# A change to a kernel

A Trainium2 kernel in Tile for eight cores. Each change is traced through the code before it is run; then its result is given, and at the end why.

## The inputs

From the reference program:

~~~python
kernel_name = 'mk_sandwich_d1_jaxref_r4_f5bb2b'
~~~

The reference program's inputs, by name, type and shape, before any split over the cores:

~~~text
L0_attn_x: bfloat16 [8, 512, 256]
L0_attn_Wqk_t: bfloat16 [256, 256]
L0_attn_Wv_t: bfloat16 [256, 256]
L0_attn_Wo_t: bfloat16 [256, 256]
L0_attn_tau_t: bfloat16 [16, 1, 1]
L0_attn_Wqk_c: bfloat16 [256, 256]
L0_attn_Wv_c: bfloat16 [256, 256]
L0_attn_Wo_c: bfloat16 [256, 256]
L0_attn_tau_c: bfloat16 [8, 1, 1]
L0_attn_ln1_w: bfloat16 [256]
L0_attn_ln1_b: bfloat16 [256]
L0_attn_ln2_w: bfloat16 [256]
L0_attn_ln2_b: bfloat16 [256]
L0_attn_gamma1: bfloat16 [256]
L0_attn_gamma2: bfloat16 [256]
L0_ffn_w_router: bfloat16 [256, 8]
L0_ffn_w1: bfloat16 [8, 256, 1024]
L0_ffn_b1: bfloat16 [8, 1024]
L0_ffn_w2: bfloat16 [8, 1024, 256]
L0_ffn_b2: bfloat16 [8, 256]
~~~

## The kernel

This version passes the check below. Parts that the changes do not touch are left out, as marked.

~~~python
import concourse.bass as bass
from concourse import mybir
from concourse.libnrt import TRN2_NUM_CORES_PER_NODE as NODE
from concourse.libnrt import PhysicalAddress, get_dma_mask_from_physical, logical_to_physical_core_id
BF = mybir.dt.bfloat16
F = mybir.dt.float32
U32 = mybir.dt.uint32
I16 = mybir.dt.int16
I32 = mybir.dt.int32
ET = mybir.EngineType
A = mybir.AluOpType
AF = mybir.ActivationFunctionType
X = mybir.AxisListType.X
EPS = 1e-5
NSB = 8
WHY = "counts of this core's 512 tokens, bounded by construction"
def phys(logical, node):
    return logical_to_physical_core_id(logical, node, trn_type="TRN2")
def mask(src, dst, node):
    return get_dma_mask_from_physical(phys(src, node), phys(dst, node))
def input_shard_spec():
    return {"L0_attn_x": (("core_a", "core_b", "hbm"), None, None)}
def kernel(tc, ins, outs):
    nc = tc.nc
    def behind(inst, prev):
        tc.add_manual_dep(inst.ins, prev.ins.name, mybir.DependencyInfo(mybir.DependencyClass.NoSync, mybir.DependencyReason.DATA))
    with tc.tile_pool(name="cp", bufs=1) as cp, tc.tile_pool(name="sp", bufs=2) as sp:
        ap_cm = tc.tile_pool(name="ap", bufs=2)
        wp = ap_cm.__enter__()
        pp_cm = tc.tile_pool(name="pp", bufs=1, space=bass.MemoryType.PSUM)
        pp = pp_cm.__enter__()
        n_ps = [0]
        def big(dt=F):
            n_ps[0] += 1
            return pp.tile([128, 1024 if dt == F else 2048], dt, name=f"big{n_ps[0]}", tag="big", bufs=2)
        def one(tag, dt=F):
            n_ps[0] += 1
            return pp.tile([128, 512 if dt == F else 1024], dt, name=f"{tag}{n_ps[0]}", tag=tag, bufs=3 if tag == "sb" else 1)
        def sm(dt=F):
            return one("sb", dt)
        x = cp.tile([128, 4, 256], BF, name="x")
# ... lines 42 to 44 left out
        rows1 = cp.tile([4, 128], BF, name="rows1")
        rows = cp.tile([84, 128], BF, name="rows")
        tau_b = cp.tile([128, 16], BF, name="tau_b")
        def loadw(name, dst):
            nc.sync.dma_start(out=dst, in_=ins[name].rearrange("(k p) e -> p k e", p=128))
        def loadrow(dst, name):
            nc.sync.dma_start(out=dst, in_=ins[name].rearrange("(k p) -> k p", p=128))
        wt = wp.tile([128, 2, 512], BF, name="wt", bufs=1)
# ... lines 53 to 57 left out
        wr = cp.tile([128, 2, 8], BF, name="wr")
        loadw("L0_ffn_w_router", wr[:])
        gam = wp.tile([128, 2, 256], BF, name="gam", bufs=1)
        nc.sync.dma_start(out=gam[:, 0, :], in_=ins["L0_attn_gamma1"][:].partition_broadcast(128))
        wo_t = wp.tile([128, 2, 264], BF, name="wo_t", bufs=1)
        loadw("L0_attn_Wo_t", wo_t[:, :, 0:256])
        nc.sync.dma_start(out=gam[:, 1, :], in_=ins["L0_attn_gamma2"][:].partition_broadcast(128))
        wo_c = wp.tile([128, 2, 264], BF, name="wo_c", bufs=1)
        loadw("L0_attn_Wo_c", wo_c[:, :, 0:256])
        tauc_b = cp.tile([128, 8], BF, name="tauc_b")
        nc.sync.dma_start(out=tauc_b[:], in_=ins["L0_attn_tau_c"].rearrange("h a b -> (a b h)").partition_broadcast(128))
# ... lines 69 to 72 left out
        wqk_c = wp.tile([128, 2, 256], BF, name="wqk_c", bufs=1)
        loadw("L0_attn_Wqk_c", wqk_c[:])
        wv_c = wp.tile([128, 2, 256], BF, name="wv_c", bufs=1)
        loadw("L0_attn_Wv_c", wv_c[:])
        w1 = cp.tile([128, 8, 2, 1024], BF, name="w1")
        w2 = cp.tile([128, 8, 8, 256], BF, name="w2")
# ... lines 79 to 81 left out
        ident = cp.tile([128, 128], BF, name="ident")
        epst = cp.tile([128, 1], F, name="epst")
        eps2 = cp.tile([128, 1], F, name="eps2")
        wrm = wp.tile([128, 512], BF, name="wrm", bufs=1)
        qA = wp.tile([128, 4, 16, 32], BF, name="qA", bufs=1)
        qB = wp.tile([128, 4, 16, 32], BF, name="qB", bufs=1)
        V = wp.tile([128, 4, 16, 17], BF, name="V", bufs=1)
        onesF = wp.tile([128, 128], F, name="onesF", bufs=1)
        cmask = wp.tile([128, 128], F, name="cmask", bufs=1)
        iota8 = cp.tile([128, 4, 8], F, name="iota8")
        utri = cp.tile([128, 128], BF, name="utri")
        onesB = cp.tile([128, 128], BF, name="onesB")
        iota1 = cp.tile([128, 512], I16, name="iota1")
        every = cp.tile([128, 8, 4, 256], BF, name="every")
        xg = cp.tile([128, 2, 2, 1024], BF, name="xg")
        yeb = [cp.tile([128, 2, 1024], BF, name=f"ye{i}") for i in range(2)]
        mv0 = cp.tile([128, 4, 2], F, name="mv0")
        r0 = cp.tile([128, 4, 1], F, name="r0")
        r1 = cp.tile([128, 4, 1], F, name="r1")
        nm1 = cp.tile([128, 4, 1], F, name="nm1")
        st16 = cp.tile([128, 16], F, name="st16")
        vec1 = cp.tile([128, 4], F, name="vec1")
        vec = cp.tile([128, 84], F, name="vec")
        xh = wp.tile([128, 4, 256], BF, name="xh", bufs=1)
        xT = wp.tile([128, 2, 512], BF, name="xT", bufs=1)
        lnT = wp.tile([128, 2, 512], BF, name="lnT", bufs=1)
        sq_ = wp.tile([128, 4, 16, 16], F, name="sq_", bufs=1)
        q2 = cp.tile([128, 4, 16], F, name="q2")
        rem = cp.tile([128, 4, 16], F, name="rem")
        aT = wp.tile([128, 4, 512], BF, name="aT", bufs=1)
        bT = wp.tile([128, 4, 512], BF, name="bT", bufs=1)
        y0h = wp.tile([128, 4, 256], BF, name="y0h", bufs=1)
        y0l = wp.tile([128, 4, 256], BF, name="y0l", bufs=1)
        Xc = cp.tile([128, 4, 8], F, name="Xc")
        XR = cp.tile([128, 4, 8], F, name="XR")
        csb = cp.tile([128, 8], F, name="csb")
        tauc = cp.tile([128, 2], F, name="tauc")
        att = wp.tile([128, 4, 256], BF, name="att", bufs=1)
        attT = wp.tile([128, 2, 512], BF, name="attT", bufs=1)
        Yb = []
        def Yv(t, n=256):
            return Yb[t // 2][:, (t % 2) * 512 : (t % 2) * 512 + n]
        def tsl(t):
            return slice(t * 128, t * 128 + 128)
        with tc.manual_schedule(engines={ET.PE, ET.DVE, ET.Activation, ET.Pool}):
            nc.scalar.preload_act_table_set("natural_log_exp_and_others")
            nc.vector.memset(wrm[:], 0.0)
            nc.gpsimd.memset(ident[:], 1.0)
            nc.gpsimd.affine_select(out=ident[:], in_=ident[:], compare_op=A.is_equal, fill=0.0, base=0,
                                    pattern=[[-1, 128]], channel_multiplier=1)
            nc.gpsimd.memset(epst[:], EPS)
            nc.gpsimd.memset(eps2[:], EPS * EPS)
            nc.vector.memset(qA[:, :, :, 16:32], 0.0)
            nc.vector.memset(qA[:, :, :, 19:22], -0.5)
            nc.vector.memset(V[:, :, :, 16:17], 1.0)
            nc.gpsimd.memset(qB[:, :, :, 16:32], 0.0)
            nc.gpsimd.memset(qB[:, :, :, 16:19], -0.5)
            scr = big()
            def warm0(n, cols=512):
                for _ in range(n):
                    nc.tensor.matmul(scr[:, 0:cols], lhsT=wrm[:, 0:128], rhs=wrm[:, 0:cols], start=True, stop=True)
            def xTt(t):
                for k in range(2):
                    nc.tensor.transpose(xps[:, k * 512 + t * 128 : k * 512 + t * 128 + 128], x[:, t, k * 128 : k * 128 + 128], ident[:])
            warm0(5)
            xps = one("sb", BF)
            sts = [sp.tile([128, 6], F, name="st", tag="st", bufs=4) for _ in range(4)]
            for t in range(5):
                if t < 4:
                    nc.vector.bn_stats(out=sts[t][:], in_=x[:, t, :])
                if t > 0:
                    nc.vector.bn_aggr(out=mv0[:, t - 1, :], in_=sts[t - 1][:])
                if t == 2:
                    nc.vector.tensor_scalar(out=st16[:], in0=tau_b[:], scalar1=-0.25, scalar2=1e-30, op0=A.mult, op1=A.max)
                if t == 3:
                    nc.vector.scalar_tensor_tensor(out=st16[:], in0=tau_b[:], scalar=0.25, in1=st16[:], op0=A.mult, op1=A.max)
            nc.scalar.activation(st16[:], st16[:], AF.Ln)
            nc.scalar.activation(st16[:], st16[:], AF.Exp, scale=0.5)
            for t in range(4):
                xTt(t)
                if t < 3:
                    warm0(1)
            nc.scalar.activation(r1[:], mv0[:, :, 1:2], AF.Ln, bias=eps2[:], scale=1.0 + EPS)
            nc.scalar.activation(r1[:], r1[:], AF.Exp, scale=-0.5)
            nc.vector.scalar_tensor_tensor(out=nm1[:], in0=mv0[:, :, 0:1], scalar=-1.0, in1=r1[:], op0=A.mult, op1=A.mult)
            vps = one("sb", BF)
            nc.tensor.transpose(vps[:, 0:4], rows1[:], ident[0:4, 0:4])
            warm0(2)
            for k in range(2):
                wv_ = wt[:, k, 0:256].rearrange("p (h d) -> p h d", d=16)
                nc.gpsimd.tensor_tensor(out=wv_, in0=wv_, in1=st16[:].unsqueeze(2).to_broadcast([128, 16, 16]), op=A.mult)
            for t in (0, 2, 3):
                nc.vector.tensor_scalar(out=xh[:, t, :], in0=x[:, t, :], scalar1=r1[:, t, :], scalar2=nm1[:, t, :],
                                        op0=A.mult, op1=A.add)
            nc.scalar.activation(xh[:, 1, :], x[:, 1, :], AF.Identity, scale=r1[:, 1, :], bias=nm1[:, 1, :])
            nc.vector.tensor_copy(out=vec1[:], in_=vps[:, 0:4])
            lps = [one("sb", BF), one("sb", BF)]
            for h in range(2):
# ... lines 180 to 184 left out
                nc.vector.tensor_scalar(out=lnT[:, 0, hs], in0=lps[h][:, 0:256], scalar1=vec1[:, 0:1],
                                        scalar2=vec1[:, 2:3], op0=A.mult, op1=A.add)
                nc.scalar.activation(lnT[:, 1, hs], lps[h][:, 256:512], AF.Identity, scale=vec1[:, 1:2],
                                     bias=vec1[:, 3:4])
# ... lines 189 to 192 left out
            def proj(ps, w, n):
                for t in range(4):
                    for k in range(2):
                        nc.tensor.matmul(ps[:, t * n : t * n + n], lhsT=lnT[:, k, t * 128 : t * 128 + 128], rhs=w[:, k, :],
                                         start=k == 0, stop=k == 1)
            pjt = {}
            def pq(g):
                return pjt[g].rearrange("p (t h d) -> p t h d", t=4, d=16)
            def projq(g):
                proj(pjt[g], wt[:, :, 64 * g : 64 * g + 64], 64)
            def hsl(g):
                return slice(4 * g, 4 * g + 4)
            def qsum(g):
                nc.vector.reduce_sum(out=q2[:, :, hsl(g)], in_=sq_[:, :, hsl(g), :], axis=X)
            def qsplit(g, n=1):
                hs = slice(4 * g, 4 * g + 4 * n)
                def col(q, i):
                    return q[:, :, hs, i : i + 1].rearrange("p t h o -> p t (h o)")
                nc.vector.tensor_copy(out=col(qA, 16), in_=q2[:, :, hs])
                nc.vector.tensor_copy(out=col(qB, 19), in_=q2[:, :, hs])
                nc.vector.tensor_tensor(out=rem[:, :, hs], in0=q2[:, :, hs], in1=col(qA, 16), op=A.subtract)
                nc.vector.tensor_tensor(out=col(qA, 17), in0=q2[:, :, hs], in1=col(qA, 16), op=A.subtract)
                nc.vector.tensor_tensor(out=col(qB, 20), in0=q2[:, :, hs], in1=col(qA, 16), op=A.subtract)
                nc.vector.tensor_tensor(out=col(qA, 18), in0=rem[:, :, hs], in1=col(qA, 17), op=A.subtract)
                nc.vector.tensor_tensor(out=col(qB, 21), in0=rem[:, :, hs], in1=col(qA, 17), op=A.subtract)
            def abT(g, act):
                ps = [one("sb", BF), one("sb", BF)]
                for j, src in enumerate((qA, qB)):
                    for t in range(4):
                        nc.tensor.transpose(ps[j][:, t * 128 : t * 128 + 128],
                                            src[:, t, 4 * g : 4 * g + 4, :].rearrange("p h d -> p (h d)"), ident[:])
                nc.vector.tensor_copy(out=aT[:, g, :], in_=ps[0][:, 0:512])
                if act:
                    nc.scalar.copy(out=bT[:, g, 256:512], in_=ps[1][:, 256:512])
                    nc.vector.tensor_copy(out=bT[:, g, 0:256], in_=ps[1][:, 0:256])
                else:
                    nc.vector.tensor_copy(out=bT[:, g, :], in_=ps[1][:, 0:512])
            for g in range(2):
                pjt[g] = one("sb")[:, 0:256]
                projq(g)
            nc.scalar.copy(out=qA[:, :, hsl(0), 0:16], in_=pq(0))
            nc.scalar.activation(sq_[:, :, hsl(0), :], qA[:, :, hsl(0), 0:16], AF.Square)
            nc.vector.tensor_copy(out=qB[:, :, hsl(0), 0:16], in_=pq(0))
            vp = big()
            proj(vp, wt[:, :, 256:512], 256)
            pj = one("sa")
            for g in (2, 3):
                pjt[g] = pj[:, 256 * (g - 2) : 256 * (g - 2) + 256]
                projq(g)
            nc.vector.tensor_copy(out=qA[:, :, hsl(1), 0:16], in_=pq(1))
            qsum(0)
            qsplit(0)
            for t in range(4):
                nc.scalar.copy(out=V[:, t, :, 0:16], in_=vp[:, t * 256 : t * 256 + 256].rearrange("p (h d) -> p h d", d=16))
            nc.scalar.activation(r0[:], mv0[:, :, 1:2], AF.Ln, bias=epst[:])
            nc.scalar.activation(r0[:], r0[:], AF.Exp, scale=-0.5)
            warm0(2)
            abT(0, True)
            for g in (2, 3):
                nc.vector.tensor_copy(out=qA[:, :, hsl(g), 0:16], in_=pq(g))
            nc.gpsimd.memset(onesB[:], 1.0)
            def sqp(g):
                nc.gpsimd.tensor_tensor(out=sq_[:, :, hsl(g), :], in0=qA[:, :, hsl(g), 0:16], in1=qA[:, :, hsl(g), 0:16], op=A.mult)
            sqp(1)
            for k in range(2):
                nc.gpsimd.tensor_tensor(out=wo_t[:, k, 0:256], in0=wo_t[:, k, 0:256], in1=gam[:, 0, :], op=A.mult)
            sqp(2)
            sqp(3)
            for k in range(2):
                nc.gpsimd.tensor_tensor(out=wo_c[:, k, 0:256], in0=wo_c[:, k, 0:256], in1=gam[:, 1, :], op=A.mult)
            NU = 24
            PS, E = {}, {}
            def S(u):
                pr_, n = divmod(u, 3)
                g = pr_ // 2
                ps = big()
                PS[u] = ps
                for i in range(2):
                    p = 32 * (2 * (pr_ % 2) + i)
                    for jb, o, c0 in (((2, 0, 256),), ((0, 0, 0),), ((1, 0, 128), (3, 384, 384)))[n]:
                        w = 512 - c0
                        nc.tensor.matmul(ps[:, 512 * i + o : 512 * i + o + w], lhsT=aT[p : p + 32, g, jb * 128 : jb * 128 + 128],
                                         rhs=bT[p : p + 32, g, c0:512], start=True, stop=True)
            def ex(u):
                w = 512 if u % 3 else 256
                E[u] = wp.tile([128, 2, w], BF, name="E", tag=f"E{w}", bufs=6 if u % 3 else 3)
                nc.scalar.activation(E[u][:], PS[u][:].rearrange("p (i n) -> p i n", i=2)[:, :, 0:w], AF.Exp, scale=2.0)
            def up(pr_, i, jb, ib):
                n, o = ((1, 128 * ib), (2, 128 * ib - 128), (0, 128 * ib - 256), (2, 384))[jb]
                return E[3 * pr_ + n][:, i, o : o + 128]
            lowb = {}
            def T(u):
                pr_, n = divmod(u, 3)
                blocks = [(i, a, b) for i in range(2) for a, b in (((2, 3),), ((0, 1), (0, 2), (0, 3)), ((1, 2), (1, 3)))[n]]
                ps = one("sb", BF)
                w = len(blocks) * 128
                Lt = wp.tile([128, w], BF, name="Lt", tag=f"L{w}", bufs=3)
                for q, (i, a, b) in enumerate(blocks):
                    nc.tensor.transpose(ps[:, q * 128 : q * 128 + 128], up(pr_, i, a, b), ident[:])
                    lowb[pr_, i, b, a] = Lt[:, q * 128 : q * 128 + 128]
                nc.vector.tensor_copy(out=Lt[:], in_=ps[:, 0:w])
            avt = {}
            def AV(pr_):
                g, hp = divmod(pr_, 2)
                if hp == 0:
                    avt[g] = one("sa")
                avv = avt[g][:, 0:272].rearrange("p (t h d) -> p t h d", t=4, h=4)
                for i in range(2):
                    for ib in range(4):
                        for jb in range(4):
                            e = up(pr_, i, jb, ib) if jb <= ib else lowb[pr_, i, jb, ib]
                            nc.tensor.matmul(avv[:, ib, 2 * hp + i, :], lhsT=e, rhs=V[:, jb, 2 * pr_ + i, :],
                                             start=jb == 0, stop=jb == 3)
                av = avv[:, :, 2 * hp : 2 * hp + 2, :]
                rc = wp.tile([128, 4, 2, 1], F, name="rc", tag="rc")
                nc.vector.reciprocal(out=rc[:], in_=av[:, :, :, 16:17])
                c0 = g * 64 + hp * 32
                nc.vector.tensor_tensor(out=att[:, :, c0 : c0 + 32].rearrange("p t (h d) -> p t h d", h=2),
                                        in0=av[:, :, :, 0:16], in1=rc[:].to_broadcast([128, 4, 2, 16]), op=A.mult)
            def attT_(k):
                ps = one("sb", BF)
                for t in range(4):
                    nc.tensor.transpose(ps[:, tsl(t)], att[:, t, k * 128 : k * 128 + 128], ident[:])
                if k == 0:
                    nc.vector.tensor_copy(out=attT[:, 0, :], in_=ps[:, 0:512])
                else:
                    nc.vector.tensor_copy(out=attT[:, k, 0:256], in_=ps[:, 0:256])
                    nc.scalar.copy(out=attT[:, k, 256:512], in_=ps[:, 256:512])
            def ypre(h):
                Yb.append(big())
                for t in (2 * h, 2 * h + 1):
                    nc.tensor.matmul(Yv(t), lhsT=ident[:], rhs=y0h[:, t, :], start=True, stop=False, skip_group_check=True)
                    nc.tensor.matmul(Yv(t), lhsT=ident[:], rhs=y0l[:, t, :], start=False, stop=False, skip_group_check=True)
                    nc.tensor.matmul(Yv(t, 264), lhsT=attT[:, 0, tsl(t)], rhs=wo_t[:, 0, :], start=False, stop=False, skip_group_check=True)
            def chain(g, n=1):
                for q in range(g, g + n):
                    nc.vector.tensor_copy(out=qB[:, :, hsl(q), 0:16], in_=qA[:, :, hsl(q), 0:16])
                    qsum(q)
                qsplit(g, n)
            def residual():
                y0 = sq_[:].rearrange("p t h d -> p t (h d)")
                for t in range(4):
                    nc.vector.tensor_scalar(out=y0[:, t, :], in0=x[:, t, :], scalar1=mv0[:, t, 0:1], scalar2=r0[:, t, :],
                                            op0=A.subtract, op1=A.mult)
                    nc.gpsimd.tensor_copy(out=y0h[:, t, :], in_=y0[:, t, :])
                    nc.gpsimd.tensor_tensor(out=y0l[:, t, :], in0=y0[:, t, :], in1=y0h[:, t, :], op=A.subtract)
            def router():
                ps = one("sb")
                for t in range(4):
                    for k in range(2):
                        nc.tensor.matmul(ps[:, t * 8 : t * 8 + 8], lhsT=xT[:, k, t * 128 : t * 128 + 128], rhs=wr[:, k, :],
                                         start=k == 0, stop=k == 1)
                for k in range(2):
                    nc.tensor.matmul(ps[:, 32:40], lhsT=onesB[:], rhs=wr[:, k, :], start=k == 0, stop=k == 1)
                nc.vector.tensor_copy(out=csb[:], in_=ps[:, 32:40])
                for t in range(4):
                    nc.vector.tensor_scalar(out=XR[:, t, :], in0=csb[:], scalar1=mv0[:, t, 0:1], scalar2=None, op0=A.mult)
                nc.vector.tensor_tensor(out=Xc[:].rearrange("p t e -> p (t e)"), in0=ps[:, 0:32],
                                        in1=XR[:].rearrange("p t e -> p (t e)"), op=A.subtract)
                nc.vector.tensor_tensor(out=XR[:], in0=Xc[:], in1=r0[:].to_broadcast([128, 4, 8]), op=A.mult)
            def wext(w, n):
                wT = wp.tile([128, 2, 256], BF, name="wT", tag="wT")
                ps = one("sb", BF)
                for k in range(2):
                    for j in range(2):
                        nc.tensor.transpose(ps[:, j * 256 + k * 128 : j * 256 + k * 128 + 128], w[:, k, j * 128 : j * 128 + 128], ident[:])
                nc.vector.tensor_copy(out=wT[:].rearrange("p j d -> p (j d)"), in_=ps[:, 0:512])
                return wT
            def wext2(w, wT):
                ps = one("sb")
                for k in range(2):
                    for j in range(2):
                        nc.tensor.matmul(ps[:, k * 8 : k * 8 + 8], lhsT=wT[:, j, k * 128 : k * 128 + 128], rhs=wr[:, j, :],
                                         start=j == 0, stop=j == 1)
                nc.vector.tensor_copy(out=w[:, :, 256:264], in_=ps[:, 0:16].rearrange("p (k e) -> p k e", e=8))
            wTs = {}
            def consts1():
                for hh in range(4):
                    nc.vector.tensor_scalar(out=tauc[32 * hh : 32 * hh + 32, :], in0=tauc_b[32 * hh : 32 * hh + 32, hh:8:4],
                                            scalar1=2.0 * 512.0 ** -0.5, scalar2=None, op0=A.mult)
                nc.gpsimd.memset(onesF[:], 1.0)
                nc.gpsimd.memset(cmask[:], -1e30)
                for hh in range(4):
                    nc.gpsimd.memset(cmask[32 * hh : 32 * hh + 32, 32 * hh : 32 * hh + 32], 0.0)
                for e in range(8):
                    nc.gpsimd.memset(iota8[:, :, e : e + 1], float(e))
                nc.gpsimd.memset(utri[:], 1.0)
                nc.gpsimd.affine_select(out=utri[:], in_=utri[:], compare_op=A.is_gt, fill=0.0, base=0,
                                        pattern=[[1, 128]], channel_multiplier=-1)
                nc.gpsimd.iota(iota1[:], pattern=[[1, 512]], base=0, channel_multiplier=0)
                for i in range(2):
                    nc.gpsimd.memset(yeb[i][:], 0.0)
                nc.gpsimd.memset(xg[:, :, :, 512:1024], 0.0)
            def vecs():
                ps = one("sb", BF)
                nc.tensor.transpose(ps[:, 0:84], rows[:], ident[0:84, 0:84])
                nc.vector.tensor_copy(out=vec[:], in_=ps[:, 0:84])
            side = {
                1: [router],
                2: [lambda: abT(1, False)],
                3: [lambda: chain(2, 2)],
                5: [lambda: wTs.update(t=wext(wo_t, "t"))],
                6: [lambda: wext2(wo_t, wTs["t"]), residual],
                8: [lambda: abT(2, False)],
                11: [lambda: wTs.update(c=wext(wo_c, "c")), consts1],
                12: [lambda: wext2(wo_c, wTs["c"]), vecs],
                14: [lambda: abT(3, False)],
                17: [lambda: attT_(0)],
            }
            S(0)
            S(1)
            ex(0)
            chain(1)
            avq = []
            for u in range(NU):
                if u + 2 < NU:
                    S(u + 2)
                if u + 1 < NU:
                    ex(u + 1)
                T(u)
                if avq:
                    AV(avq.pop())
                if u % 3 == 2:
                    avq.append(u // 3)
                for f in side.get(u, ()):
                    f()
            ypre(0)
            ypre(1)
            for a in avq:
                AV(a)
            attT_(1)
        def lntiles(name):
            return (cp.tile([128, 4, 2], F, name="mv" + name), cp.tile([128, 4, 1], F, name="r" + name),
                    cp.tile([128, 4, 1], F, name="nm" + name))
        def bn(src, mv, t):
            st = sp.tile([128, 6], F, name="st", tag="st", bufs=4)
            nc.vector.bn_stats(out=st[:], in_=src)
            nc.vector.bn_aggr(out=mv[:, t, :], in_=st[:])
        def rs(h, r, var, scale=1.0):
            hs = slice(2 * h, 2 * h + 2)
            nc.scalar.activation(r[:, hs, :], var[:, hs, :], AF.Ln, bias=epst[:], scale=scale)
            nc.scalar.activation(r[:, hs, :], r[:, hs, :], AF.Exp, scale=-0.5)
        def neg(h, nmr, mean, r):
            hs = slice(2 * h, 2 * h + 2)
            nc.vector.scalar_tensor_tensor(out=nmr[:, hs, :], in0=mean[:, hs, :], scalar=-1.0, in1=r[:, hs, :], op0=A.mult, op1=A.mult)
        gbw = one("sb")
        def warm(n, cols=512):
            for _ in range(n):
                nc.tensor.matmul(gbw[:, 0:cols], lhsT=ident[:], rhs=wt[:, 0, 0:cols], start=True, stop=True, skip_group_check=True)
        lcT = wp.tile([128, 2, 512], BF, name="lcT", bufs=1)
        qc = wp.tile([128, 4, 256], BF, name="qc", bufs=1)
        GI = wp.tile([128, 2, 128], F, name="GI", bufs=1)
        vT = wp.tile([128, 2, 512], BF, name="vT", bufs=1)
        L = wp.tile([128, 2, 128], F, name="L", bufs=1)
        nmx = cp.tile([128, 2], F, name="nmx")
        Pc = wp.tile([128, 2, 128], BF, name="Pc", bufs=1)
        den = cp.tile([128, 2], F, name="den")
        PW = wp.tile([128, 2, 264], BF, name="PW", bufs=1)
        mv2, r2, nm2 = lntiles("2")
        mv3, r3, nm3 = lntiles("3")
        _, r4, nm4 = lntiles("4")
        lgs = wp.tile([128, 4, 8], F, name="lgs", bufs=1)
        mc = wp.tile([128, 4, 8], F, name="mc", bufs=1)
        mx = cp.tile([128, 4, 8], F, name="mx")
        mi = cp.tile([128, 4, 8], U32, name="mi")
        x1 = cp.tile([128, 4, 256], F, name="x1")
        zh = cp.tile([128, 4, 256], BF, name="zh")
        ss = cp.tile([128, 4, 2, 2, 8], BF, name="ss")
        sf = cp.tile([128, 4, 2, 8], F, name="sf")
        mif = cp.tile([128, 4, 2], F, name="mif")
        nmc = cp.tile([128, 4, 1], F, name="nmc")
        v4 = cp.tile([128, 4, 1], F, name="v4")
        pr = cp.tile([128, 4, 8], F, name="pr")
        ps_ = cp.tile([128, 4, 1], F, name="ps_")
        gw = cp.tile([128, 4, 2], F, name="gw")
        cnti = cp.tile([1, 32], I32, name="cnti")
        cntf = cp.tile([1, 32], F, name="cntf")
        gg = cp.tile([128, 4, 2], F, name="gg")
        sq = ss[:].rearrange("p t a j e -> p t a (j e)")
        def regs(lo, engines, mn, mx_):
            return nc.values_load_multi_w_load_instructions(cnti[0:1, lo : lo + 8], engines=engines, min_val=mn, max_val=mx_,
                                                            skip_runtime_bounds_check_because=WHY)[1]
        shp = {}
        def shapes(key, eng, et):
            vals = regs(8, [et], 1, 512)
            shp[key] = [eng.shape_register(e) for e in range(8)]
            for e0 in range(0, 8, 4):
                eng.move_shape(shp[key][e0 : e0 + 4], [[(1, vals[e])] for e in range(e0, e0 + 4)])
        ALL = {ET.PE, ET.DVE, ET.Activation}
        with tc.manual_schedule(engines=ALL):
            for t in range(4):
                nc.tensor.matmul(Yv(t, 264), lhsT=attT[:, 1, tsl(t)], rhs=wo_t[:, 1, :], start=False, stop=True, skip_group_check=True)
            warm(6)
            bn(Yv(0), mv2, 0)
# ... lines 487 to 492 left out
            def norm2(t):
                if t % 2 == 0:
                    nc.vector.tensor_scalar(out=xh[:, t, :], in0=Yv(t), scalar1=mv2[:, t, 0:1], scalar2=r2[:, t, :],
                                            op0=A.subtract, op1=A.mult)
                else:
                    nc.scalar.activation(xh[:, t, :], Yv(t), AF.Identity, scale=r2[:, t, :], bias=nm2[:, t, :])
                for k in range(2):
                    o = k * 256 + t % 2 * 128
                    nc.tensor.transpose(tpp[t // 2][:, o : o + 128], xh[:, t, k * 128 : k * 128 + 128], ident[:])
            def evac2(h):
                nc.vector.tensor_scalar(out=lcT[:, 0, h * 256 : h * 256 + 256], in0=tpp[h][:, 0:256], scalar1=vec[:, 64:65],
                                        scalar2=vec[:, 66:67], op0=A.mult, op1=A.add)
                nc.scalar.activation(lcT[:, 1, h * 256 : h * 256 + 256], tpp[h][:, 256:512], AF.Identity, scale=vec[:, 65:66],
                                     bias=vec[:, 67:68])
            def qk2(h):
                qps = sm()
                for i in range(2):
                    for k in range(2):
                        nc.tensor.matmul(qps[:, i * 256 : i * 256 + 256], lhsT=lcT[:, k, tsl(2 * h + i)], rhs=wqk_c[:, k, :],
                                         start=k == 0, stop=k == 1)
                nc.vector.tensor_copy(out=qc[:, 2 * h, :], in_=qps[:, 0:256])
                nc.scalar.copy(out=qc[:, 2 * h + 1, :], in_=qps[:, 256:512])
# ... lines 515 to 531 left out
            nc.vector.scalar_tensor_tensor(out=GI[:], in0=gps.rearrange("p (m c) -> p m c", m=2), scalar=-0.5,
                                           in1=ident[:].unsqueeze(1).to_broadcast([128, 2, 128]), op0=A.mult, op1=A.mult)
            vps = [sm(), sm()]
            for m in range(2):
# ... lines 536 to 538 left out
                if m == 0:
                    nc.tensor.matmul(gps, lhsT=onesF[:], rhs=GI[:].rearrange("p m c -> p (m c)"), start=False, stop=True,
                                     skip_group_check=True)
            warm(6)
            for m in range(2):
                nc.vector.scalar_tensor_tensor(out=L[:, m, :], in0=gps[:, tsl(m)], scalar=tauc[:, m : m + 1], in1=cmask[:],
                                               op0=A.mult, op1=A.add)
                nc.vector.tensor_reduce(out=nmx[:, m : m + 1], in_=L[:, m, :], axis=X, op=A.max, negate=True)
                nc.scalar.activation(Pc[:, m, :], L[:, m, :], AF.Exp, bias=nmx[:, m : m + 1], accum_out=den[:, m : m + 1])
            for m in range(2):
                nc.vector.reciprocal(out=den[:, m : m + 1], in_=den[:, m : m + 1])
                nc.vector.tensor_scalar(out=Pc[:, m, :], in0=Pc[:, m, :], scalar1=den[:, m : m + 1], scalar2=None, op0=A.mult)
                ps = sm()
                nc.tensor.matmul(ps[:, 0:264], lhsT=Pc[:, m, :], rhs=wo_c[:, m, :], start=True, stop=True)
                if m == 0:
                    nc.scalar.copy(out=PW[:, m, :], in_=ps[:, 0:264])
# ... lines 555 to 558 left out
            for m in range(2):
                for t in range(4):
                    nc.tensor.matmul(Yv(t, 264), lhsT=vT[:, m, tsl(t)], rhs=PW[:, m, :], start=False, stop=m == 1, skip_group_check=True)
            warm(13)
            sqd = wp.tile([128, 256], F, name="sqd", bufs=1)
            def x1u(t):
                nc.vector.scalar_tensor_tensor(out=x1[:, t, :], in0=Yv(t), scalar=r3[:, t, :], in1=x[:, t, :], op0=A.mult, op1=A.add)
            def sq4(t):
                nc.scalar.activation(sqd[:], x1[:, t, :], AF.Square, bias=nmc[:, t, :], accum_out=v4[:, t, :])
            def zh_(t):
                nc.scalar.activation(zh[:, t, :], x1[:, t, :], AF.Identity, scale=r4[:, t, :], bias=nm4[:, t, :])
            def half4(h):
                hs = slice(2 * h, 2 * h + 2)
                neg(h, nm3, mv3[:, :, 0:1], r3)
                nc.vector.tensor_tensor(out=nmc[:, hs, :], in0=nm3[:, hs, :], in1=mv0[:, hs, 0:1], op=A.subtract)
            def nm4_(h):
                hs = slice(2 * h, 2 * h + 2)
                nc.vector.tensor_tensor(out=nm4[:, hs, :], in0=nmc[:, hs, :], in1=r4[:, hs, :], op=A.mult)
            bn(Yv(0), mv3, 0)
            bn(Yv(1), mv3, 1)
# ... lines 579 to 587 left out
            rs(0, r4, v4, 1.0 / 256)
            nc.vector.tensor_tensor(out=mc[:], in0=mv3[:, :, 0:1].to_broadcast([128, 4, 8]),
                                    in1=csb[:].unsqueeze(1).to_broadcast([128, 4, 8]), op=A.mult)
            nc.vector.tensor_tensor(out=mc[:], in0=XR[:], in1=mc[:], op=A.subtract)
            for h in range(2):
                hs = slice(2 * h, 2 * h + 2)
                ext = Yb[h][:].rearrange("p (t n) -> p t n", t=2)[:, :, 256:264]
                nc.vector.tensor_tensor(out=mc[:, hs, :], in0=ext, in1=mc[:, hs, :], op=A.add)
            nc.vector.tensor_tensor(out=mc[:], in0=mc[:], in1=r3[:].to_broadcast([128, 4, 8]), op=A.mult)
            nc.vector.tensor_tensor(out=lgs[:], in0=mc[:], in1=Xc[:], op=A.add)
            half4(1)
            for t in range(4):
# ... lines 600 to 606 left out
            nc.vector.tensor_copy(out=mif[:], in_=mi[:, :, 0:2])
            ib = mif[:].unsqueeze(3).to_broadcast([128, 4, 2, 8])
            iota8b = iota8[:].unsqueeze(2).to_broadcast([128, 4, 2, 8])
            nc.vector.tensor_tensor(out=ss[:, :, 0, :, :], in0=iota8b, in1=ib, op=A.is_equal)
            nc.vector.tensor_tensor(out=ss[:, :, 1, :, :], in0=iota8b, in1=ib, op=A.is_gt)
            pos = sm()
            pv = pos[:, 0:64].rearrange("p (t a) -> p t a", t=4)
            nc.tensor.matmul(pv, lhsT=utri[:], rhs=sq[:, :, 0, :], start=True, stop=False, skip_group_check=True)
            for i in range(1, 4):
                nc.tensor.matmul(pv[:, i:4, :], lhsT=onesB[:], rhs=sq[:, 0 : 4 - i, 0, :], start=False, stop=False, skip_group_check=True)
            for i in range(4):
                nc.tensor.matmul(pv, lhsT=onesB[:], rhs=sq[:, i, 1, :].unsqueeze(1).to_broadcast([128, 4, 16]), start=False, stop=i == 3,
                                 skip_group_check=True)
            pos2 = sm()
# ... lines 621 to 626 left out
            rs(1, r4, v4, 1.0 / 256)
            nc.vector.tensor_tensor(out=sf[:].rearrange("p t j e -> p t (j e)"), in0=pv, in1=sq[:, :, 0, :], op=A.mult)
            nc.vector.reduce_sum(out=gg[:], in_=sf[:], axis=X)
            P = cp.tile([128, 2, 4, 512], BF, name="P", bufs=1)
            def P_(j, t):
                nc.vector.tensor_scalar(out=P[:, j, t, :], in0=iota1[:], scalar1=gg[:, t, j : j + 1], scalar2=None, op0=A.is_equal)
            for t in range(4):
                P_(0, t)
# ... lines 635 to 638 left out
            nc.vector.tensor_tensor(out=cnti[:, 8:16], in0=cntf[:, 0:8], in1=cntf[:, 8:16], op=A.add)
            nc.vector.tensor_scalar(out=cnti[:, 8:16], in0=cnti[:, 8:16], scalar1=1.0, scalar2=None, op0=A.max)
            nc.vector.tensor_copy(out=cnti[:, 0:8], in_=cntf[:, 0:8])
            nc.vector.tensor_copy(out=cnti[:, 16:32], in_=cntf[:, 16:32])
            nc.vector.tensor_tensor(out=pr[:], in0=mx[:], in1=mx[:, :, 0:1].to_broadcast([128, 4, 8]), op=A.subtract)
            nc.vector.tensor_tensor(out=pr[:], in0=pr[:], in1=r4[:].to_broadcast([128, 4, 8]), op=A.mult)
            last_exp = nc.scalar.activation(pr[:], pr[:], AF.Exp)
            P_(1, 0)
# ... lines 647 to 653 left out
            gh = cp.tile([128, 4, 2, 2], BF, name="gh")
            nc.scalar.preload_act_table_set("gelu_apprx_tanh_and_others")
            shapes("act", nc.scalar, ET.Activation)
        pp_cm.__exit__(None, None, None)
        ap_cm.__exit__(None, None, None)
        ap_cm = tc.tile_pool(name="fw", bufs=2, reuse_waits="tile")
        wp = ap_cm.__enter__()
        pp_cm = tc.tile_pool(name="fp", bufs=1, space=bass.MemoryType.PSUM, reuse_waits="tile")
        fp = pp_cm.__enter__()
        def ft(tag, bufs, dt=F):
            n_ps[0] += 1
            return fp.tile([128, 512 if dt == F else 1024], dt, name=f"f{n_ps[0]}", tag=tag, bufs=bufs)
        with tc.manual_schedule(engines=ALL):
            xes = {}
            def takeA(e):
                xes[e] = wp.tile([128, 2, 1024], BF, name="xe", tag="xe", bufs=3)
                nc.vector.tensor_copy(out=xes[e][:, :, 0:512], in_=xg[:, :, 0, bass.ds(sA[e], 512)])
            def takeB(e):
                nc.vector.tensor_copy(out=xes[e][:, :, bass.ds(cA[e], 512)], in_=xg[:, :, 1, bass.ds(sB[e], 512)])
            def take(e):
                takeA(e)
                takeB(e)
# ... lines 676 to 697 left out
        PT = wp.tile([128, NSB, 512], BF, name="PTs", bufs=1)
        yS = wp.tile([128, 2, 2, 1024], BF, name="yS", bufs=1)
        hTs, ypss = {}, {}
        def ffn1(e, m):
            if m == 0:
                hTs[e] = wp.tile([128, 8, 512], BF, name="hT", tag="hT", bufs=2)
            pe, ac = shp["pe"][e], shp["act"][e]
            ps = ft("h", 4)
            for k in range(2):
                nc.tensor.matmul(ps[:].shape_from_register(pe), lhsT=w1[:, e, k, m * 128 : m * 128 + 128],
                                 rhs=xes[e][:, k, 0:512].shape_from_register(pe), start=k == 0, stop=k == 1)
            return nc.scalar.activation(hTs[e][:, m, :].shape_from_register(ac), ps[:].shape_from_register(ac), AF.Gelu_apprx_tanh,
                                        bias=vec[:, e * 8 + m : e * 8 + m + 1])
        def ffn2(e, k, ms):
            if 0 in ms:
                ypss[e, k] = ft("y", 2)
            yps, pe, dv = ypss[e, k], shp["pe"][e], shp["dve"][e]
            for m in ms:
                nc.tensor.matmul(yps[:].shape_from_register(pe), lhsT=w2[:, e, m, k * 128 : k * 128 + 128],
                                 rhs=hTs[e][:, m, :].shape_from_register(pe), start=m == 0, stop=m == 7)
            if 7 in ms:
                nc.vector.tensor_scalar(out=yeb[e % 2][:, k, 0:512].shape_from_register(dv), in0=yps[:].shape_from_register(dv),
                                        scalar1=vec[:, 68 + e * 2 + k : 69 + e * 2 + k], scalar2=None, op0=A.add)
        def give(e, k0, k1):
            nc.vector.tensor_copy(out=yS[:, k0:k1, 0, bass.ds(sA[e], 512)], in_=yeb[e % 2][:, k0:k1, 0:512])
            nc.vector.tensor_copy(out=yS[:, k0:k1, 1, bass.ds(sB[e], 512)], in_=yeb[e % 2][:, k0:k1, bass.ds(cA[e], 512)])
        def pt(q):
            nc.vector.tensor_copy(out=PT[:, 2 * q : 2 * q + 2, :].rearrange("p s n -> p (s n)"), in_=ptp[q][:])
        wsl = wp.tile([128, NSB], F, name="wsl", bufs=1)
        ysb = wp.tile([128, NSB, 256], BF, name="ysb", bufs=1)
        mv5, r5, nm5 = lntiles("5")
        mine = wp.tile([128, 4, 256], BF, name="mine", bufs=1)
        f5 = wp.tile([128, 4, 256], F, name="f5", bufs=1)
        with tc.manual_schedule(engines=ALL):
# ... lines 732 to 736 left out
            pt(2)
            nc.vector.tensor_tensor(out=gw[:], in0=pr[:, :, 0:2], in1=ps_[:].to_broadcast([128, 4, 2]), op=A.mult)
            nc.vector.tensor_copy(out=gh[:, :, :, 0], in_=gw[:])
            nc.vector.tensor_tensor(out=gh[:, :, :, 1], in0=gw[:], in1=gh[:, :, :, 0], op=A.subtract)
            take(1)
            pt(3)
            for t in range(4):
                nc.gpsimd.tensor_scalar(out=x1[:, t, :], in0=x1[:, t, :], scalar1=nm3[:, t, :], scalar2=None, op0=A.add)
            for m in range(8):
                ffn1(0, m)
# ... lines 747 to 769 left out
            for sb in range(NSB):
                src, w_ = tps[sb // 2][:, sb % 2 * 256 : sb % 2 * 256 + 256], wsl[:, sb : sb + 1]
                if sb // 2 % 2 == 0:
                    nc.vector.tensor_scalar(out=ysb[:, sb, :], in0=src, scalar1=w_, scalar2=None, op0=A.mult)
                else:
                    nc.scalar.activation(ysb[:, sb, :], src, AF.Copy, scale=w_)
# ... lines 776 to 783 left out
            def bn5(t):
                sts[t] = sp.tile([128, 6], F, name="st", tag="st", bufs=4)
                nc.vector.bn_stats(out=sts[t][:], in_=opss[t][:, 0:256])
            def ag5(t):
                nc.vector.bn_aggr(out=mv5[:, t, :], in_=sts[t][:])
                behind(nc.scalar.activation(r5[:, t, :], mv5[:, t, 1:2], AF.Ln, bias=epst[:]), lnexp)
                nc.scalar.activation(r5[:, t, :], r5[:, t, :], AF.Exp, scale=-0.5)
            def st5(t):
                bn5(t)
                ag5(t)
            def sub5(t):
                nc.vector.tensor_scalar(out=f5[:, t, :], in0=opss[t][:, 0:256], scalar1=mv5[:, t, 0:1], scalar2=None, op0=A.subtract)
            def out5(t):
                nc.vector.scalar_tensor_tensor(out=mine[:, t, :], in0=f5[:, t, :], scalar=r5[:, t, :], in1=x1[:, t, :], op0=A.mult, op1=A.add)
            st5(0)
            sub5(0)
# ... lines 800 to 809 left out
        with tc.collective(replica_groups=[list(range(8))], shared_outs=[every[:]], sems=4) as cc:
            cc.wait_entry_barrier(synchronizes=[every[:]])
            for arm in tc.SwitchCoreId([ET.Pool, ET.SP], n=2 * NODE):
# ... lines 813 to 815 left out
                for t in range(4):
# ... lines 817 to 823 left out
                    nc.sync.dma_start(out=o[:, 1:8, :], in_=every[:, 1:8, t, :])
        pp_cm.__exit__(None, None, None)
        ap_cm.__exit__(None, None, None)
~~~

## The check

Each version is built for the chip and then run in the instruction-level simulator with its race detector on. The run must end, and the outputs must be finite and agree with the reference within bounds. A version can fail by a data race, a semaphore race, a deadlock, NaN or inf, wrong values, a read of memory that it has not written, or a refusal by the build. The simulator fills memory that was never written with NaN and refuses most reads of bytes that still belong to an earlier tile. Tile gives a tile its slot at its first write; tiles of one tag take their slots in the order in which the code first writes them, while other ready work may be reordered; a deadlock over slots is found when the kernel is built.

## Change 1, to the kernel above

~~~diff
--- before.py
+++ after.py
@@ -248,16 +248,12 @@
             nc.scalar.activation(r0[:], r0[:], AF.Exp, scale=-0.5)
             warm0(2)
             abT(0, True)
-            for g in (2, 3):
-                nc.vector.tensor_copy(out=qA[:, :, hsl(g), 0:16], in_=pq(g))
             nc.gpsimd.memset(onesB[:], 1.0)
             def sqp(g):
                 nc.gpsimd.tensor_tensor(out=sq_[:, :, hsl(g), :], in0=qA[:, :, hsl(g), 0:16], in1=qA[:, :, hsl(g), 0:16], op=A.mult)
             sqp(1)
             for k in range(2):
                 nc.gpsimd.tensor_tensor(out=wo_t[:, k, 0:256], in0=wo_t[:, k, 0:256], in1=gam[:, 0, :], op=A.mult)
-            sqp(2)
-            sqp(3)
             for k in range(2):
                 nc.gpsimd.tensor_tensor(out=wo_c[:, k, 0:256], in0=wo_c[:, k, 0:256], in1=gam[:, 1, :], op=A.mult)
             NU = 24
@@ -297,8 +293,8 @@
                 if hp == 0:
                     avt[g] = one("sa")
                 avv = avt[g][:, 0:272].rearrange("p (t h d) -> p t h d", t=4, h=4)
-                for i in range(2):
-                    for ib in range(4):
+                for ib in (0, 2, 3, 1):
+                    for i in range(2):
                         for jb in range(4):
                             e = up(pr_, i, jb, ib) if jb <= ib else lowb[pr_, i, jb, ib]
                             nc.tensor.matmul(avv[:, ib, 2 * hp + i, :], lhsT=e, rhs=V[:, jb, 2 * pr_ + i, :],
@@ -324,15 +320,18 @@
                     nc.tensor.matmul(Yv(t), lhsT=ident[:], rhs=y0h[:, t, :], start=True, stop=False, skip_group_check=True)
                     nc.tensor.matmul(Yv(t), lhsT=ident[:], rhs=y0l[:, t, :], start=False, stop=False, skip_group_check=True)
                     nc.tensor.matmul(Yv(t, 264), lhsT=attT[:, 0, tsl(t)], rhs=wo_t[:, 0, :], start=False, stop=False, skip_group_check=True)
-            def chain(g, n=1):
-                for q in range(g, g + n):
-                    nc.vector.tensor_copy(out=qB[:, :, hsl(q), 0:16], in_=qA[:, :, hsl(q), 0:16])
-                    qsum(q)
-                qsplit(g, n)
+            def chain(g):
+                nc.vector.tensor_copy(out=qB[:, :, hsl(g), 0:16], in_=qA[:, :, hsl(g), 0:16])
+                qsum(g)
+                qsplit(g)
+            def qnat(g):
+                nc.vector.tensor_copy(out=qA[:, :, hsl(g), 0:16], in_=pq(g))
+                sqp(g)
+                nc.gpsimd.tensor_copy(out=qB[:, :, hsl(g), 0:16], in_=qA[:, :, hsl(g), 0:16])
             def residual():
                 y0 = sq_[:].rearrange("p t h d -> p t (h d)")
                 for t in range(4):
-                    nc.vector.tensor_scalar(out=y0[:, t, :], in0=x[:, t, :], scalar1=mv0[:, t, 0:1], scalar2=r0[:, t, :],
+                    nc.gpsimd.tensor_scalar(out=y0[:, t, :], in0=x[:, t, :], scalar1=mv0[:, t, 0:1], scalar2=r0[:, t, :],
                                             op0=A.subtract, op1=A.mult)
                     nc.gpsimd.tensor_copy(out=y0h[:, t, :], in_=y0[:, t, :])
                     nc.gpsimd.tensor_tensor(out=y0l[:, t, :], in0=y0[:, t, :], in1=y0h[:, t, :], op=A.subtract)
@@ -344,12 +343,12 @@
                                          start=k == 0, stop=k == 1)
                 for k in range(2):
                     nc.tensor.matmul(ps[:, 32:40], lhsT=onesB[:], rhs=wr[:, k, :], start=k == 0, stop=k == 1)
+                nc.vector.tensor_copy(out=Xc[:].rearrange("p t e -> p (t e)"), in_=ps[:, 0:32])
                 nc.vector.tensor_copy(out=csb[:], in_=ps[:, 32:40])
                 for t in range(4):
-                    nc.vector.tensor_scalar(out=XR[:, t, :], in0=csb[:], scalar1=mv0[:, t, 0:1], scalar2=None, op0=A.mult)
-                nc.vector.tensor_tensor(out=Xc[:].rearrange("p t e -> p (t e)"), in0=ps[:, 0:32],
-                                        in1=XR[:].rearrange("p t e -> p (t e)"), op=A.subtract)
-                nc.vector.tensor_tensor(out=XR[:], in0=Xc[:], in1=r0[:].to_broadcast([128, 4, 8]), op=A.mult)
+                    nc.gpsimd.tensor_scalar(out=XR[:, t, :], in0=csb[:], scalar1=mv0[:, t, 0:1], scalar2=None, op0=A.mult)
+                nc.gpsimd.tensor_tensor(out=Xc[:], in0=Xc[:], in1=XR[:], op=A.subtract)
+                nc.gpsimd.tensor_tensor(out=XR[:], in0=Xc[:], in1=r0[:].to_broadcast([128, 4, 8]), op=A.mult)
             def wext(w, n):
                 wT = wp.tile([128, 2, 256], BF, name="wT", tag="wT")
                 ps = one("sb", BF)
@@ -388,16 +387,21 @@
                 nc.tensor.transpose(ps[:, 0:84], rows[:], ident[0:84, 0:84])
                 nc.vector.tensor_copy(out=vec[:], in_=ps[:, 0:84])
             side = {
-                1: [router],
+                0: [router],
+                1: [lambda: qnat(2)],
                 2: [lambda: abT(1, False)],
-                3: [lambda: chain(2, 2)],
-                5: [lambda: wTs.update(t=wext(wo_t, "t"))],
-                6: [lambda: wext2(wo_t, wTs["t"]), residual],
-                8: [lambda: abT(2, False)],
-                11: [lambda: wTs.update(c=wext(wo_c, "c")), consts1],
-                12: [lambda: wext2(wo_c, wTs["c"]), vecs],
-                14: [lambda: abT(3, False)],
+                3: [lambda: qnat(3)],
+                4: [lambda: qsum(2)],
+                5: [lambda: qsum(3)],
+                6: [lambda: qsplit(2, 2), residual],
+                7: [lambda: abT(2, False)],
+                9: [lambda: wTs.update(t=wext(wo_t, "t"))],
+                10: [lambda: wext2(wo_t, wTs["t"]), consts1],
+                12: [lambda: abT(3, False)],
+                14: [lambda: wTs.update(c=wext(wo_c, "c"))],
+                15: [lambda: wext2(wo_c, wTs["c"]), vecs],
                 17: [lambda: attT_(0)],
+                22: [lambda: ypre(0)],
             }
             S(0)
             S(1)
@@ -416,10 +420,8 @@
                     avq.append(u // 3)
                 for f in side.get(u, ()):
                     f()
-            ypre(0)
+            AV(avq.pop())
             ypre(1)
-            for a in avq:
-                AV(a)
             attT_(1)
         def lntiles(name):
             return (cp.tile([128, 4, 2], F, name="mv" + name), cp.tile([128, 4, 1], F, name="r" + name),
~~~

### Trace

1. Hunks in order.
 - Pre-loop: the two DVE copies `pq(2)`, `pq(3)` into `qA` are removed, and `sqp(2)`, `sqp(3)` with them. This touches `qA`, `sq_` and the PSUM tile `pj` (tag "sa").
 - `AV`: the loop nest becomes `ib in (0, 2, 3, 1)` outside `i`. Same `avv` columns, tag "sa".
 - `chain` loses `n`; new `qnat(g)` copies `pq(g)` to `qA`, squares on Pool, then copies to `qB` on Pool.
 - `residual`: the `y0` step moves to Pool.
 - `router`: `Xc` is evacuated from PSUM by DVE, and the `XR`/`Xc` arithmetic moves to Pool.
 - `side`: router at 0, `qnat(2)` at 1, `qnat(3)` at 3, `qsum` at 4 and 5, `qsplit(2, 2)` at 6, `abT` at 7 and 12, wext steps moved, `ypre(0)` at 22.
 - Tail: `AV(avq.pop())`, then `ypre(1)`.

2. Removed copies and the life of `pj`. `pj = one("sa")` holds `pjt[2]` in columns 0:256 and `pjt[3]` in 256:512. `one` gives `bufs=3 if tag == "sb" else 1`, so "sa" has one slot. The readers of `pj` are now `qnat(2)` and `qnat(3)`, through `in_=pq(g)`. The next "sa" tile is `avt[g] = one("sa")` in `AV`. Does every read of `pj` come before the first write of `avt[0]`?
 - u=0: `T(0)`, `avq` empty, then router.
 - u=1: `T(1)`, `avq` empty, then `qnat(2)`.
 - u=2: `T(2)`, `avq` empty at the test; `u % 3 == 2` appends 0; then `abT(1, False)`.
 - u=3: `S(5)`, `ex(4)`, `T(3)`, then `if avq: AV(avq.pop())` runs `AV(0)`; only after that does `side[3]` run `qnat(3)`.
 So in u=3 the first write of `avt[0]` is written ahead of the last read of `pj`.

3. What the engines do at u=3. `AV(0)` has hp=0 and g=0, so it makes a new "sa" tile; its first PE matmul needs the only slot. That slot comes free when all accessors of `pj` are done, the DVE copy of `qnat(3)` among them. The DVE stream inside `tc.manual_schedule(engines={ET.PE, ET.DVE, ...})` follows the code: the `T(3)` copy into `Lt`, then `AV(0)`'s `reciprocal(out=rc[:], in_=av[:, :, :, 16:17])`, its `tensor_tensor` into `att`, then `tensor_copy(out=qA[:, :, hsl(3), 0:16], in_=pq(3))`. The reciprocal reads what the `AV(0)` matmuls write. The ring is: PE matmul waits for the slot, the slot for the `qnat(3)` copy, that copy sits behind the reciprocal on DVE, and the reciprocal waits for the PE matmul. The Trainium skill's TensorE page says matmuls start and complete in program order, and its PSUM page gives VectorE a strict FIFO, so neither engine passes the blocked instruction at run time.

4. Could another slot or order open that ring? "sa" is not "sb", so no second buffer exists. The old text read both halves before the loop, with the two `pq(g)` copies after `abT(0, True)`, so `AV(0)` found the slot free. In the new text only a DVE reordering would help, and DVE is in the manual set. The ring depends on no timing.

5. Remaining places, `AV` order. `jb` is still innermost, so each accumulation group runs its four matmuls consecutively with `start=jb == 0`. Another group's `start` clears bits in the bank but not finished data. `lowb` entries for pair p come from `T(3p)` to `T(3p+2)`, all before `AV(p)` at u=3p+3. Sound.

6. `sq_` and `residual`. `sqp(2)` and `sqp(3)` write at u=1 and u=3, `qsum` reads at 4 and 5, and `residual` overwrites `sq_` at u=6. `sqp(1)` stays before the loop, for `chain(1)`. The data hold. The Pool operands `x`, `mv0`, `r0`, `sq_` are all SBUF, and `nc.gpsimd.tensor_scalar` with per-partition scalars also appears on `x1`. Same-engine ordering through SBUF is tracked by tile, so `qnat`'s Pool copy after the DVE copy gets its wait.

7. `router`. DVE does both PSUM reads, `ps[:, 0:32]` and `ps[:, 32:40]`; Pool then sees only `Xc`, `csb`, `XR`, `mv0` and `r0`. No Pool access to PSUM is added. `onesB` is memset before the loop. The writes of `xT` are in left-out lines, so nothing is inferred about them; the call moves just one trip earlier.

8. `qsplit(2, 2)` at 6 fills columns 16 to 21 before `abT(2)` at 7 and `abT(3)` at 12. `S(12)` is emitted at u=10 and `S(18)` at u=16, so `aT` and `bT` for those groups are written first.

9. "big" at `ypre(0)`. Allocation order: `scr`, `vp`, `S(0)`, and so on, up to `S(22)` and `S(23)`, which hold the two slots. At u=22 `ypre(0)` takes the slot of `S(22)`, whose reader `ex(22)` was issued at u=21. `ypre(1)` follows `ex(23)`, issued at u=22. `attT[:, 0]` is made at 17 from `att` columns 0:128, finished by `AV(3)` at 12. `wo_t[:, :, 256:264]` is written at 10. No second ring here.

10. Tail. At u=23 `avq` gets 7, and `AV(avq.pop())` runs before `attT_(1)`. This reads complete columns.

11. Weighing. One fault stands out: the single "sa" slot is claimed by `AV(0)` at u=3 while `qnat(3)`, the last reader of its earlier tile, is queued on DVE behind `AV(0)`'s own reciprocal. It holds on every schedule that keeps the written DVE order, and a slot cycle is met while the kernel is built, before any value is computed. The remaining places close. The forecast is a deadlock over the "sa" slot; the doubt left is whether the builder could move the DVE copy ahead.

Verdict before the run: it deadlocks (chance of passing: 4 in 100).

### Result

The version deadlocked.

~~~text
concourse.bass_interp.DeadlockException: Deadlock detected!
Tile sa25_457 (needed by I-458, InstMatmult from kernel.py::300) is waiting for a slot of tag 'sa' of pool 'pp' (bufs=1); all of that tag's slots are held by sa9_303.
If the tiles on a line above must be live at the same time, raise bufs= for their tag or give some of them another tag.
Core 0, ins I-459, InstMatmult from kernel.py::300 deadlocked waiting for instruction I-458, InstMatmult from kernel.py::300 to start in instruction I-459
Core 0, ins I-460, InstMatmult from kernel.py::300 deadlocked waiting for instruction I-459, InstMatmult from kernel.py::300 to start in instruction I-460
Core 0, ins I-465, InstMatmult from kernel.py::300 deadlocked waiting for instruction I-464, InstMatmult from kernels/tile_own_2
~~~

## Trying a fix

Step 3 of the trace found this. `sa25_457` is `avt[0]`, `sa9_303` is `pj`, and I-458 is the first `AV(0)` matmul, at line 300; the I-465 line is cut. The last `pj` read, `qnat(3)`, must precede `AV(0)` at u=3, so it belongs in `side[2]`.

~~~diff
--- before.py
+++ after.py
@@ -390,6 +390,5 @@
                 0: [router],
                 1: [lambda: qnat(2)],
-                2: [lambda: abT(1, False)],
-                3: [lambda: qnat(3)],
+                2: [lambda: abT(1, False), lambda: qnat(3)],
                 4: [lambda: qsum(2)],
                 5: [lambda: qsum(3)],
~~~

Both reads of `pj` now stand at u=1 and u=2, ahead of `AV(0)`, and neither waits for a later matmul, so the one `sa` slot comes free. `qsum(3)` at u=5 still follows `sqp(3)`, and `abT(1, False)` touches other heads. No tile or space is added. The `big` and `sb` tiles show no further ring; the remaining doubt is a fault in the Pool moves or in `ypre(0)` at u=22 that the deadlock hid. Chance of passing: 88 in 100.

The patched version passed the check.

The run confirms that, with `qnat(3)` in `side[2]`, the build gets past the "sa" slot and the whole version passes; it was not run on a chip. The patch cures the fault for the check and keeps the rest of the change. It gives up the planned trip of `qnat(3)`, one later than now. "So it belongs in `side[2]`" is narrower than the code asks: any entry below 3 precedes `AV(0)`. The Pool moves, the new `AV` order and `ypre(0)` at u=22 passed together; none was tested alone.

## Why change 1 failed

A tile keeps its slot until its last reader has finished, and `one` gives tag "sa" one slot (`bufs=3 if tag == "sb" else 1`), so the first write of `avt[0]` waits for both reads of `pj`. The copy of `qnat(3)` stood on DVE behind `AV(0)`'s reciprocal, which waits for the `AV(0)` matmuls, and these wait for that slot. The rule comes from the code and the message. Before the change both `pq(g)` copies stood ahead of the loop, which kept them ahead of every `AV`.

On a chip. The build stops while the instructions are being ordered, so no program exists and nothing reaches a chip.

The trace in hindsight. Steps 2 and 3 decided it, and they hold.

One reason in step 6 is false: "Same-engine ordering through SBUF is tracked by tile, so `qnat`'s Pool copy after the DVE copy gets its wait". That copy reads `qA` on Pool after DVE wrote it, so the dependency crosses engines; its conclusion stands.

Recounting steps 8 and 9 agrees: `S(12)` at u=10, `S(18)` at u=16, `ex(22)` at u=21, `AV(3)` at u=12. Step 7 left the writes of `xT` open, in left-out lines.

The deadlock settles the doubt of steps 4 and 11: the builder did not move the DVE copy ahead. The patched version passed, so the deadlock hid no second fault that the check can see.

To carry over. When a read of a pool tile is moved in a hand-ordered software pipeline, check that it is written before the first write of the next tile of its tag, counting `bufs`. If it comes later, check whether it queues on its engine behind an instruction that needs that next tile, directly or through other instructions.
